# A change to a kernel

A Trainium2 kernel in Tile for eight cores. Each change is traced through the code before it is run; then its result is given, and at the end why.

## The inputs

From the reference program:

~~~python
kernel_name = 'mk_flamingo_gated_d1_seqx_r4_3c7e83'
~~~

The reference program's inputs, by name, type and shape, before any split over the cores:

~~~text
x: bfloat16 [16, 512, 256]
ctx_1024: bfloat16 [16, 1601, 256]
g_xattn: bfloat16 [1]
g_ffn: bfloat16 [1]
L0_xattn_Wq: bfloat16 [256, 256]
L0_xattn_bq: bfloat16 [256]
L0_xattn_Wk: bfloat16 [256, 256]
L0_xattn_bk: bfloat16 [256]
L0_xattn_Wv: bfloat16 [256, 256]
L0_xattn_bv: bfloat16 [256]
L0_xattn_Wo: bfloat16 [256, 256]
L0_xattn_bo: bfloat16 [256]
L0_ffn_gw1: bfloat16 [64, 256]
L0_ffn_gb1: bfloat16 [64]
L0_ffn_gw2: bfloat16 [8, 64]
L0_ffn_gb2: bfloat16 [8]
L0_ffn_qWm: bfloat16 [256, 256]
L0_ffn_qU: bfloat16 [8, 256, 16]
L0_ffn_qS: bfloat16 [8, 16]
L0_ffn_qV: bfloat16 [8, 16, 256]
L0_ffn_qb: bfloat16 [256]
L0_ffn_kWm: bfloat16 [256, 256]
L0_ffn_kU: bfloat16 [8, 256, 16]
L0_ffn_kS: bfloat16 [8, 16]
L0_ffn_kV: bfloat16 [8, 16, 256]
L0_ffn_kb: bfloat16 [256]
L0_ffn_vWm: bfloat16 [256, 256]
L0_ffn_vU: bfloat16 [8, 256, 16]
L0_ffn_vS: bfloat16 [8, 16]
L0_ffn_vV: bfloat16 [8, 16, 256]
L0_ffn_vb: bfloat16 [256]
L0_ffn_oWm: bfloat16 [256, 256]
L0_ffn_oU: bfloat16 [8, 256, 16]
L0_ffn_oS: bfloat16 [8, 16]
L0_ffn_oV: bfloat16 [8, 16, 256]
L0_ffn_ob: bfloat16 [256]
~~~

## The kernel

This version passes the check below. Lines that stand in the diff are not repeated here, as marked.

~~~python
import numpy as np
import concourse.tile as tile
import concourse.bass as bass
from concourse import mybir
F32 = mybir.dt.float32
# ... lines 6 to 17 stand in the diff
    pools = []
    def pool(name, bufs, space=None):
        cm = tc.tile_pool(name=name, bufs=bufs, space=space) if space else tc.tile_pool(name=name, bufs=bufs)
        p = cm.__enter__()
        pools.append(cm)
        return p
    const = pool("const", 1)
    big = pool("big", 1)
    work = pool("work", 2)
    small = pool("small", 2)
    pp = pool("pp", 4)
# ... lines 29 to 97 stand in the diff
        fw[p + "Wm"] = wload(f"L0_ffn_{p}Wm", nc.sync)
# ... lines 99 to 130 stand in the diff
            for par in range(2):
# ... lines 132 to 311 stand in the diff
        gr = small.tile([128, 1], F32, name="gr", tag="gr")
        nc.vector.reciprocal(gr[:], gsum[:])
# ... lines 314 to 320 stand in the diff
            wp = psm([128, 2, C], F32, "weff")
            for it in range(2):
                nc.tensor.matmul(wp[:, it, :], lhsT=fw[p + "V"][:, it * 128:(it + 1) * 128], rhs=ug[:], start=it == 0, stop=False, skip_group_check=True)
            for it in range(2):
                for ot in range(2):
# ... lines 326 to 369 stand in the diff
~~~

## The check

Each version is built for the chip and then run in the instruction-level simulator with its race detector on. The run must end, and the outputs must be finite and agree with the reference within bounds. A version can fail by a data race, a semaphore race, a deadlock, NaN or inf, wrong values, a read of memory that it has not written, or a refusal by the build. The simulator fills memory that was never written with NaN and refuses most reads of bytes that still belong to an earlier tile. Tile gives a tile its slot at its first write; tiles of one tag take their slots in the order in which the code first writes them, while other ready work may be reordered; a deadlock over slots is found when the kernel is built.

## Change 1, to the kernel above

~~~diff
--- before.py
+++ after.py
@@ -6,12 +6,46 @@
 BF = mybir.dt.bfloat16
 ALU = mybir.AluOpType
 ACTF = mybir.ActivationFunctionType
-AX = mybir.AxisListType
+ET = mybir.EngineType
 C, T, S, H, D = 256, 512, 1601, 16, 16
 E, R = 8, 16
 def input_shard_spec():
     ax = ("core_a", "core_b", "hbm")
     return {"x": (ax, None, None), "ctx_1024": (ax, None, None)}
+class Fill:
+    def __init__(self):
+        self.q = []
+        self.urgent = []
+        self.done = set()
+    def add(self, gen):
+        self.q.append(gen)
+    def step(self):
+        while self.q:
+            try:
+                tok = next(self.q[0])
+                if tok is not None:
+                    self.done.add(tok)
+                return True
+            except StopIteration:
+                self.q.pop(0)
+        return False
+    def ustep(self):
+        while self.urgent:
+            try:
+                tok = next(self.urgent[0])
+                if tok is not None:
+                    self.done.add(tok)
+                return True
+            except StopIteration:
+                self.urgent.pop(0)
+        return False
+    def ensure(self, tok):
+        while tok not in self.done:
+            if not self.ustep() and not self.step():
+                raise RuntimeError(f"no work left that makes {tok}")
+    def drain(self):
+        while self.step():
+            pass
 def kernel(tc, ins, outs):
     nc = tc.nc
     out = outs[0]
@@ -29,69 +63,76 @@
     ps_s = pool("ps_s", 2, bass.MemoryType.PSUM)
     ps_av = pool("ps_av", 1, bass.MemoryType.PSUM)
     ps_m = pool("ps_m", 1, bass.MemoryType.PSUM)
-    tab = np.zeros((128, 128 + 2 + 8 + 8), np.float32)
-    tab[:, :128] = np.eye(128)
-    pidx = np.arange(128)
-    tab[:, 128] = (pidx % 32) < 16
-    tab[:, 129] = (pidx % 32) >= 16
-    tab[pidx, 130 + pidx // 16] = 1.0
-    tab[:, 138:146] = np.arange(8)[None, :]
-    tabd = nc.inline_tensor(tab, name="ctab")
-    ctab = const.tile([128, 146], F32, name="ctab_sb")
-    nc.gpsimd.dma_start(out=ctab[:], in_=tabd[:, :])
-    ident = const.tile([128, 128], BF, name="ident")
-    nc.vector.tensor_copy(ident[:], ctab[:, 0:128])
-    parm = ctab[:, 128:130]
-    emask = ctab[:, 130:138]
-    iota8 = ctab[:, 138:146]
-    ones64 = const.tile([64, 128], F32, name="ones64")
-    nc.gpsimd.memset(ones64[:], 1.0)
-    neg1 = const.tile([128, 128], F32, name="neg1")
-    nc.gpsimd.memset(neg1[:], -1.0)
-    epst = const.tile([128, 1], F32, name="epst")
-    nc.gpsimd.memset(epst[:], 1e-5)
     def ld(eng, shape, src, name, dt=BF):
         t = const.tile(shape, dt, name=name)
         eng.dma_start(out=t[:], in_=src)
         return t
-    x_sb = []
-    ctx_sb = []
-    for b in range(2):
-        x_sb.append(big.tile([128, 4, C], BF, name=f"x{b}"))
-        ctx_sb.append(big.tile([128, 13, C], BF, name=f"ctx{b}"))
+    x_sb = [big.tile([128, 4, C], BF, name=f"x{b}") for b in range(2)]
+    ctx_sb = [big.tile([128, 13, C], BF, name=f"ctx{b}") for b in range(2)]
     def load_x(b, eng):
         eng.dma_start(out=x_sb[b][:], in_=ins["x"][b, :, :].rearrange("(m p) c -> p m c", p=128))
-    def load_ctx(b, chunks, eng):
-        for c0, c1 in chunks:
-            if c1 <= 12:
-                eng.dma_start(out=ctx_sb[b][:, c0:c1, :],
-                              in_=ins["ctx_1024"][b, c0 * 128:c1 * 128, :].rearrange("(k p) c -> p k c", p=128))
-            else:
-                eng.dma_start(out=ctx_sb[b][0:65, 12, :], in_=ins["ctx_1024"][b, 1536:1601, :])
+    def load_ctx(b, c0, c1, eng):
+        if c1 <= 12:
+            eng.dma_start(out=ctx_sb[b][:, c0:c1, :],
+                          in_=ins["ctx_1024"][b, c0 * 128:c1 * 128, :].rearrange("(k p) c -> p k c", p=128))
+        else:
+            eng.dma_start(out=ctx_sb[b][0:65, 12, :], in_=ins["ctx_1024"][b, 1536:1601, :])
     def wload(name, eng):
         return ld(eng, [128, 2, C], ins[name][:, :].rearrange("(t p) c -> p t c", p=128), name)
     def colload(name, eng):
         return ld(eng, [128, 2], ins[name][:].rearrange("(t p) -> p t", p=128), name)
     def bcast(name, n, eng):
         return ld(eng, [128, n], ins[name][:][None, :].to_broadcast([128, n]), name)
+    ident = const.tile([128, 128], BF, name="ident")
+    nc.gpsimd.memset(ident[:], 0.0)
+    nc.gpsimd.affine_select(out=ident[:], in_=ident[:], compare_op=ALU.not_equal, fill=1.0, base=0,
+                            pattern=[[-1, 128]], channel_multiplier=1)
+    epst = const.tile([128, 1], F32, name="epst")
+    nc.gpsimd.memset(epst[:], 1e-5)
+    tab = np.zeros((128, 2 + 8 + 8), np.float32)
+    pidx = np.arange(128)
+    tab[:, 0] = (pidx % 32) < 16
+    tab[:, 1] = (pidx % 32) >= 16
+    tab[pidx, 2 + pidx // 16] = 1.0
+    tab[:, 10:18] = np.arange(8)[None, :]
+    tabd = nc.inline_tensor(tab, name="ctab")
     load_x(0, nc.sync)
     Wq = wload("L0_xattn_Wq", nc.scalar)
+    load_ctx(0, 0, 4, nc.sync)
     Wk = wload("L0_xattn_Wk", nc.scalar)
-    load_ctx(0, [(0, 4)], nc.sync)
-    bq = colload("L0_xattn_bq", nc.gpsimd)
+    ctab = ld(nc.sync, [128, 18], tabd[:, :], "ctab_sb", F32)
+    bq = colload("L0_xattn_bq", nc.sync)
     Wv = wload("L0_xattn_Wv", nc.scalar)
-    load_ctx(0, [(4, 8), (8, 12), (12, 13)], nc.sync)
-    bvb = bcast("L0_xattn_bv", C, nc.gpsimd)
-    gx = bcast("g_xattn", 1, nc.gpsimd)
-    gf = bcast("g_ffn", 1, nc.gpsimd)
+    bvb = bcast("L0_xattn_bv", C, nc.sync)
+    parm = ctab[:, 0:2]
+    emask = ctab[:, 2:10]
+    iota8 = ctab[:, 10:18]
+    load_ctx(0, 4, 8, nc.sync)
+    load_ctx(0, 8, 12, nc.sync)
+    load_ctx(0, 12, 13, nc.sync)
+    ones64 = const.tile([64, 128], F32, name="ones64")
+    neg1 = const.tile([128, 128], F32, name="neg1")
+    kTs, vas = [], []
+    for b in range(2):
+        kTs.append(big.tile([128, 2, 1664], BF, name=f"kT{b}"))
+        vas.append(big.tile([128, 13, 8, 4, 16], BF, name=f"va{b}"))
+    fkTs = [big.tile([128, 2, T], BF, name=f"fkT{b}") for b in range(2)]
+    fvas = [big.tile([128, 4, 8, 4, 16], BF, name=f"fva{b}") for b in range(2)]
+    nc.gpsimd.memset(vas[0][:, 0:4, :, 1:3, :], 1.0)
+    nc.gpsimd.memset(vas[0][:, 4:13, :, 1:3, :], 1.0)
+    nc.gpsimd.memset(kTs[0][:, :, 1601:1664], 0.0)
+    load_x(1, nc.sync)
+    for c0 in (0, 4, 8, 12):
+        load_ctx(1, c0, min(c0 + 4, 12) if c0 < 12 else 13, nc.sync)
     Wo = wload("L0_xattn_Wo", nc.sync)
-    load_x(1, nc.sync)
-    load_ctx(1, [(0, 4), (4, 8), (8, 12), (12, 13)], nc.sync)
-    tgx = const.tile([128, 1], F32, name="tgx")
-    tgf = const.tile([128, 1], F32, name="tgf")
-    nc.scalar.activation(tgx[:], gx[:], ACTF.Tanh)
-    nc.scalar.activation(tgf[:], gf[:], ACTF.Tanh)
-    nc.scalar.preload_act_table_set("natural_log_exp_and_others")
+    gx = bcast("g_xattn", 1, nc.sync)
+    gf = bcast("g_ffn", 1, nc.sync)
+    nc.gpsimd.memset(vas[1][:, :, :, 1:3, :], 1.0)
+    nc.gpsimd.memset(kTs[1][:, :, 1601:1664], 0.0)
+    nc.gpsimd.memset(ones64[:], 1.0)
+    nc.gpsimd.memset(neg1[:], -1.0)
+    for b in range(2):
+        nc.gpsimd.memset(fvas[b][:, :, :, 1:3, :], 1.0)
     fw = {}
     fb = {}
     for p in "qkvo":
@@ -99,32 +140,29 @@
         fw[p + "V"] = ld(nc.sync, [128, C], ins[f"L0_ffn_{p}V"][:, :, :].rearrange("e r d -> (e r) d"), p + "V")
         u = const.tile([128, 2, E, R], BF, name=p + "U")
         for t in range(2):
-            nc.gpsimd.dma_start(out=u[:, t, :, :], in_=ins[f"L0_ffn_{p}U"][:, t * 128:(t + 1) * 128, :].rearrange("e p r -> p e r"))
+            nc.sync.dma_start(out=u[:, t, :, :], in_=ins[f"L0_ffn_{p}U"][:, t * 128:(t + 1) * 128, :].rearrange("e p r -> p e r"))
         fw[p + "U"] = u
-        fw[p + "S"] = ld(nc.gpsimd, [128, 1], ins[f"L0_ffn_{p}S"][:, :].rearrange("e r -> (e r)")[:, None], p + "S")
-    fb["q"] = colload("L0_ffn_qb", nc.gpsimd)
-    fb["v"] = bcast("L0_ffn_vb", C, nc.gpsimd)
+        fw[p + "S"] = ld(nc.sync, [128, 1], ins[f"L0_ffn_{p}S"][:, :].rearrange("e r -> (e r)")[:, None], p + "S")
+    fb["q"] = colload("L0_ffn_qb", nc.sync)
+    fb["v"] = bcast("L0_ffn_vb", C, nc.sync)
     gw1 = ld(nc.sync, [64, C], ins["L0_ffn_gw1"][:, :], "gw1")
     gw2 = ld(nc.sync, [8, 64], ins["L0_ffn_gw2"][:, :], "gw2")
-    gb1 = ld(nc.gpsimd, [64, 1], ins["L0_ffn_gb1"][:][:, None], "gb1")
-    gb2b = bcast("L0_ffn_gb2", 8, nc.gpsimd)
+    gb1 = ld(nc.sync, [64, 1], ins["L0_ffn_gb1"][:][:, None], "gb1")
+    gb2b = bcast("L0_ffn_gb2", 8, nc.sync)
     def psm(shape, dt, name):
         return ps_m.tile(shape, dt, name=name, tag="m")
-    def wtrans(W, name):
-        pt = psm([128, 2, C], BF, f"pt_{name}")
+    man = tc.manual_schedule(engines={ET.PE, ET.Activation, ET.DVE})
+    man.__enter__()
+    nc.scalar.preload_act_table_set("natural_log_exp_and_others")
+    def evac(dst, src, act):
+        if act:
+            nc.scalar.activation(dst, src, ACTF.Copy)
+        else:
+            nc.vector.tensor_copy(dst, src)
+    def wtrans(W, pt):
         for it in range(2):
             for ot in range(2):
                 nc.tensor.transpose(pt[:, it, ot * 128:(ot + 1) * 128], W[:, ot, it * 128:(it + 1) * 128], ident[:])
-        return pt
-    def wt_sb(W, name):
-        pt = wtrans(W, name)
-        w = const.tile([128, 2, C], BF, name=f"{name}T")
-        nc.vector.tensor_copy(w[:], pt[:])
-        return w
-    def col_f32(b, name):
-        f = const.tile([128, 2], F32, name=name)
-        nc.vector.tensor_copy(f[:], b[:])
-        return f
     def masked_wo(pt, bias_name, pl, name):
         w = pl.tile([128, 2, 2, C], BF, name=name)
         for t in range(2):
@@ -132,180 +170,277 @@
                 nc.vector.tensor_scalar(w[:, t, par, :], pt(t), parm[:, par:par + 1], None, op0=ALU.mult)
         nc.sync.dma_start(out=w[0:1, 0, 1, :], in_=ins[bias_name][:][None, :])
         return w
-    def layernorm(src, b, tagp):
+    def ln_stats(src, st, mv, ms):
+        for m in ms:
+            nc.vector.bn_stats(st[:, m, :], src[:, m, :])
+        for m in ms:
+            nc.vector.bn_aggr(mv[:, m, :], st[:, m, :])
+    def ln_rstd(mv, rstd):
+        nc.scalar.activation(rstd[:], mv[:, :, 1], ACTF.Ln, bias=epst[:], scale=1.0)
+        nc.scalar.activation(rstd[:], rstd[:], ACTF.Exp, scale=-0.5)
+    def ln_apply(xn, src, mv, rstd, m):
+        nc.vector.tensor_scalar(xn[:, m, :], src[:, m, :], mv[:, m, 0:1], rstd[:, m:m + 1], op0=ALU.subtract, op1=ALU.mult)
+    def xn_trans(xn, pt, ms):
+        for m in ms:
+            for ct in range(2):
+                nc.tensor.transpose(pt[:, ct, m * 128:(m + 1) * 128], xn[:, m, ct * 128:(ct + 1) * 128], ident[:])
+    def proj_mm(p, WT, t, rhs, c0, n):
+        for ct in range(2):
+            nc.tensor.matmul(p, lhsT=WT[:, ct, t * 128:(t + 1) * 128], rhs=rhs[:, ct, c0:c0 + n], start=ct == 0, stop=ct == 1)
+    def q_evac(qm, p, bias, t, par):
+        nc.vector.tensor_scalar(qm[:, t, par, :], p, bias[:, t:t + 1], parm[:, par:par + 1], op0=ALU.add, op1=ALU.mult)
+    def v_mm(p, srcT, WT, kt, n):
+        for ct in range(2):
+            nc.tensor.matmul(p, lhsT=srcT[:, ct, kt * 128:kt * 128 + n], rhs=WT[:, ct, :], start=ct == 0, stop=ct == 1)
+    def v_evac(va, kt, p, bias, n):
+        nc.vector.tensor_tensor(va[:n, kt, :, 0:4:3, :], p.rearrange("p (i a d) -> p i a d", a=2, d=16),
+                                bias[:n].rearrange("p (i a d) -> p i a d", a=2, d=16), op=ALU.add)
+    def new_ln(tagp):
         st = small.tile([128, 4, 6], F32, name=f"st{tagp}", tag="st")
         mv = small.tile([128, 4, 2], F32, name=f"mv{tagp}", tag="mv")
+        rstd = small.tile([128, 4], F32, name=f"rstd{tagp}", tag="rstd")
+        xn = work.tile([128, 4, C], BF, name=f"xn{tagp}", tag="xn")
+        xnT = work.tile([128, 2, T], BF, name=f"xnT{tagp}", tag="xnT")
+        return st, mv, rstd, xn, xnT
+    def new_qm(tagp):
+        return work.tile([128, 2, 2, T], BF, name=f"qm{tagp}", tag="qm")
+    WT = {k: const.tile([128, 2, C], BF, name=f"{k}T") for k in ("Wq", "Wk", "Wv")}
+    bqf = const.tile([128, 2], F32, name="bqf")
+    qms = {}
+    ctxT = [work.tile([128, 2, 1664], BF, name=f"ctxT{b}", tag="ctxT", bufs=1) for b in range(1)]
+    def kw(kt):
+        return 65 if kt == 12 else 128
+    def ctx_trans(b, c0, pt):
+        for kt in range(c0, min(c0 + 4, 13)):
+            n = kw(kt)
+            for ct in range(2):
+                nc.tensor.transpose(pt[:, ct, (kt - c0) * 128:(kt - c0) * 128 + n], ctx_sb[b][:n, kt, ct * 128:(ct + 1) * 128], ident[:n, :n])
+    def ctx_trans_evac(b, c0, pt, dst, act=False):
+        w = sum(kw(kt) for kt in range(c0, min(c0 + 4, 13)))
+        evac(dst[:, :, c0 * 128:c0 * 128 + w], pt[:, :, :w], act)
+        return w
+    sA = ps_s.tile([128, 3, T], F32, name="sA", tag="s")
+    sB = ps_s.tile([128, 3, T], F32, name="sB", tag="s")
+    sAb = [sA[:, i, :].bitcast(BF) for i in range(3)]
+    sBb = [sB[:, i, :].bitcast(BF) for i in range(3)]
+    w3 = [a[:, 0:512].rearrange("p (t c) -> p t c", t=2) for a in sAb]
+    qm0 = new_qm("c0")
+    qms[("c", 0)] = qm0
+    st0, mv0, rstd0, xn0, xnT0 = new_ln("c0")
+    ctxT0 = ctxT[0]
+    pxT = sBb[0].rearrange("p (t c) -> p t c", t=2)
+    pcT = psm([128, 2, T], BF, "pcT")
+    ln_stats(x_sb[0], st0, mv0, range(4))
+    ln_rstd(mv0, rstd0)
+    wtrans(Wq, w3[0])
+    evac(WT["Wq"][:], w3[0], True)
+    ctx_trans(0, 0, pcT)
+    evac(ctxT0[:, :, 0:512], pcT[:], True)
+    wtrans(Wk, w3[1])
+    evac(WT["Wk"][:], w3[1], True)
+    pk = ps_av.tile([128, T], F32, name="pk", tag="av")
+    proj_mm(pk[:], WT["Wk"], 0, ctxT0, 0, 512)
+    evac(kTs[0][:, 0, 0:512], pk[:], True)
+    for m in range(4):
+        ln_apply(xn0, x_sb[0], mv0, rstd0, m)
+    xn_trans(xn0, pxT, range(4))
+    nc.vector.tensor_copy(bqf[:], bq[:])
+    evac(xnT0[:, 0, :], pxT[:, 0, :], False)
+    evac(xnT0[:, 1, :], pxT[:, 1, :], True)
+    proj_mm(sB[:, 1, :], WT["Wq"], 0, xnT0, 0, T)
+    q_evac(qm0, sB[:, 1, :], bqf, 0, 0)
+    wtrans(Wv, w3[2])
+    evac(WT["Wv"][:], w3[2], False)
+    F = Fill()
+    def k_step(WTk, srcT, kT, t, c0, w):
+        p = psm([128, T], F32, "kp")
+        proj_mm(p[:, :w], WTk, t, srcT, c0, w)
+        nc.vector.tensor_copy(kT[:, t, c0:c0 + w], p[:, :w])
+    def v_step(WTv, srcT, va, bias, kts, nw):
+        p = psm([128, 2, C], F32, "vp")
+        for i, kt in enumerate(kts):
+            v_mm(p[:nw(kt), i, :], srcT, WTv, kt, nw(kt))
+        for i, kt in enumerate(kts):
+            v_evac(va, kt, p[:nw(kt), i, :], bias, nw(kt))
+    def chunk_gen(b, cT, c0, first_done=False, k_ts=(0, 1)):
+        kts = list(range(c0, min(c0 + 4, 13)))
+        w = sum(kw(kt) for kt in kts)
+        if not first_done:
+            pt = psm([128, 2, T], BF, "ctp")
+            ctx_trans(b, c0, pt)
+            ctx_trans_evac(b, c0, pt, cT)
+            yield
+            for t in k_ts:
+                k_step(WT["Wk"], cT, kTs[b], t, c0 * 128, w)
+                yield ("k", b, t, c0 // 4)
+        for i in range(0, len(kts), 2):
+            v_step(WT["Wv"], cT, vas[b], bvb, kts[i:i + 2], kw)
+            for kt in kts[i:i + 2]:
+                F.done.add(("v", b, kt))
+            yield
+    def prep_c0():
+        for c0 in (0, 4, 8, 12):
+            yield from chunk_gen(0, ctxT0, c0, first_done=c0 == 0, k_ts=(0,))
+        q_evac_step(0, 1)
+        yield ("q", "c", 0, 0, 1)
+        for c0 in (0, 4, 8, 12):
+            w = sum(kw(kt) for kt in range(c0, min(c0 + 4, 13)))
+            k_step(WT["Wk"], ctxT0, kTs[0], 1, c0 * 128, w)
+            yield ("k", 0, 1, c0 // 4)
+        q_step(qm0, xnT0, WT["Wq"], bqf, 1)
+        for par in range(2):
+            F.done.add(("q", "c", 0, 1, par))
+        yield
+    def q_evac_step(t, par):
+        p = psm([128, T], F32, "qp")
+        proj_mm(p[:], WT["Wq"], t, xnT0, 0, T)
+        q_evac(qm0, p[:], bqf, t, par)
+    def q_step(qm, xnT, WTq, bias, t):
+        p = psm([128, T], F32, "qp")
+        proj_mm(p[:], WTq, t, xnT, 0, T)
+        for par in range(2):
+            q_evac(qm, p[:], bias, t, par)
+    def ln_gen(src, L):
+        st, mv, rstd, xn, xnT = L
         for m in range(4):
-            nc.vector.bn_stats(st[:, m, :], src[:, m, :])
-            nc.vector.bn_aggr(mv[:, m, :], st[:, m, :])
-        rstd = small.tile([128, 4], F32, name=f"rstd{tagp}", tag="rstd")
-        nc.scalar.activation(rstd[:], mv[:, :, 1], ACTF.Ln, bias=epst[:], scale=1.0)
-        nc.scalar.activation(rstd[:], rstd[:], ACTF.Exp, scale=-0.5)
-        xn = work.tile([128, 4, C], BF, name=f"xn{tagp}", tag="xn")
-        for m in range(4):
-            nc.vector.tensor_scalar(xn[:, m, :], src[:, m, :], mv[:, m, 0:1], rstd[:, m:m + 1], op0=ALU.subtract, op1=ALU.mult)
-        pt = psm([128, 2, T], BF, f"xnTp{tagp}")
-        for m in range(4):
-            for ct in range(2):
-                nc.tensor.transpose(pt[:, ct, m * 128:(m + 1) * 128], xn[:, m, ct * 128:(ct + 1) * 128], ident[:])
-        xnT = work.tile([128, 2, T], BF, name=f"xnT{tagp}", tag="xnT")
-        nc.vector.tensor_copy(xnT[:], pt[:])
-        return xnT, mv, rstd
-    def qproj(xnT, WT, bias, tagp):
-        qm = work.tile([128, 2, 2, T], BF, name=f"qm{tagp}", tag="qm")
+            ln_stats(src, st, mv, [m])
+            yield
+        ln_rstd(mv, rstd)
+        yield
+        for m in range(0, 4, 2):
+            ln_apply(xn, src, mv, rstd, m)
+            ln_apply(xn, src, mv, rstd, m + 1)
+            yield
+        pt = psm([128, 2, T], BF, "xnTp")
+        xn_trans(xn, pt, range(4))
+        evac(xnT[:], pt[:], False)
+        yield
+    def prep_c1():
+        L = new_ln("c1")
+        yield from ln_gen(x_sb[1], L)
+        qm = new_qm("c1")
+        qms[("c", 1)] = qm
         for t in range(2):
-            p = psm([128, T], F32, f"qp{tagp}{t}")
-            for ct in range(2):
-                nc.tensor.matmul(p[:], lhsT=WT[:, ct, t * 128:(t + 1) * 128], rhs=xnT[:, ct, :], start=ct == 0, stop=ct == 1)
-            for par in range(2):
-                nc.vector.tensor_scalar(qm[:, t, par, :], p[:], bias[:, t:t + 1], parm[:, par:par + 1], op0=ALU.add, op1=ALU.mult)
-        return qm
-    def kproj(srcT, WT, kT, c0, n):
-        for t in range(2):
-            p = psm([128, n], F32, "kp")
-            for ct in range(2):
-                nc.tensor.matmul(p[:], lhsT=WT[:, ct, t * 128:(t + 1) * 128], rhs=srcT[:, ct, c0:c0 + n], start=ct == 0, stop=ct == 1)
-            nc.vector.tensor_copy(kT[:, t, c0:c0 + n], p[:])
-    def vproj(srcT, WT, bias, va, kt, n):
-        p = psm([128, C], F32, "vp")
+            q_step(qm, L[4], WT["Wq"], bqf, t)
+            F.done.add(("q", "c", 1, t, 0))
+            F.done.add(("q", "c", 1, t, 1))
+            yield
+        cT = work.tile([128, 2, 1664], BF, name="ctxT1", tag="ctxT", bufs=1)
+        for c0 in (0, 4, 8, 12):
+            yield from chunk_gen(1, cT, c0)
+    UT = {}
+    WoT = []
+    consts = {}
+    def prep_weights():
+        tg = const.tile([128, 2], F32, name="tg")
+        e2 = const.tile([128, 2], F32, name="e2")
+        nc.scalar.activation(e2[:, 0:1], gx[:], ACTF.Exp, scale=2.0)
+        nc.scalar.activation(e2[:, 1:2], gf[:], ACTF.Exp, scale=2.0)
+        nc.vector.tensor_scalar(e2[:], e2[:], 1.0, None, op0=ALU.add)
+        nc.vector.reciprocal(e2[:], e2[:])
+        nc.vector.tensor_scalar(tg[:], e2[:], -2.0, 1.0, op0=ALU.mult, op1=ALU.add)
+        consts["tgx"] = tg[:, 0:1]
+        consts["tgf"] = tg[:, 1:2]
+        yield
+        pt = psm([128, 2, C], BF, "pt_Wo")
+        wtrans(Wo, pt)
+        WoT.append(masked_wo(lambda t: pt[:, t, :], "L0_xattn_bo", const, "WoT"))
+        yield
+        gw1T = const.tile([128, 2, 64], F32, name="gw1T")
+        pt = psm([128, 2, 64], BF, "gw1p")
         for ct in range(2):
-            nc.tensor.matmul(p[:n], lhsT=srcT[:, ct, kt * 128:kt * 128 + n], rhs=WT[:, ct, :], start=ct == 0, stop=ct == 1)
-        v3 = "p (i a d) -> p a i d"
-        for par in range(2):
-            nc.vector.tensor_tensor(va[:n, kt, par, :, par, :], p[:n].rearrange(v3, a=2, d=16)[:, par],
-                                    bias[:n].rearrange(v3, a=2, d=16)[:, par], op=ALU.add)
-    shuf = [[16 + (i % 16) for i in range(32)], [i % 16 for i in range(32)]]
-    def attention(qm, kT, va, nkt, last, tagp):
-        on = work.tile([128, 2, 2, T], BF, name=f"on{tagp}", tag="on")
-        for t in range(2):
-            for par in range(2):
-                av = ps_av.tile([128, T], F32, name="av", tag="av")
-                units = [(kt, j) for kt in range(nkt) for j in range(4)]
-                for u0 in range(0, len(units), 3):
-                    us = units[u0:u0 + 3]
-                    n = len(us)
-                    s = ps_s.tile([128, 3, T], F32, name="s", tag="s")
-                    for u, (kt, j) in enumerate(us):
-                        r = slice(32 * j, 32 * j + 32)
-                        nc.tensor.matmul(s[:, u, :], lhsT=kT[r, t, kt * 128:kt * 128 + 128], rhs=qm[r, t, par, :], start=True, stop=True)
-                    pt = pp.tile([128, 3, T], BF, name="p", tag="p")
-                    nc.scalar.activation(pt[:, :n, :], s[:, :n, :], ACTF.Exp, scale=0.25)
-                    for u, (kt, j) in enumerate(us):
-                        rows = last if kt == nkt - 1 else 128
-                        i = 4 * t + j
-                        nc.tensor.matmul(av[32 * j:32 * j + 32, :], lhsT=va[:rows, kt, par, i, :, :].rearrange("p a d -> p (a d)"),
-                                         rhs=pt[:rows, u, :], start=kt == 0, stop=kt == nkt - 1)
-                xo = work.tile([128, T], F32, name="xo", tag="xo")
-                nc.vector.tensor_copy(xo[:], av[:])
-                ro = work.tile([128, T], F32, name="ro", tag="ro")
-                nc.vector.stream_shuffle(ro[:], xo[:], shuf[par])
-                rc = work.tile([128, T], F32, name="rc", tag="rc")
-                nc.vector.reciprocal(rc[:], ro[:])
-                nc.vector.tensor_tensor(on[:, t, par, :], xo[:], rc[:], op=ALU.mult)
-        return on
-    def outproj(on, w, dst, tg, res):
+            nc.tensor.transpose(pt[:, ct, :], gw1[:, ct * 128:(ct + 1) * 128], ident[:64, :64])
+        nc.vector.tensor_copy(gw1T[:], pt[:])
+        consts["gw1T"] = gw1T
+        yield
+        gw2T = const.tile([64, 8], F32, name="gw2T")
+        pt = psm([64, 8], BF, "gw2p")
+        nc.tensor.transpose(pt[:], gw2[:], ident[:8, :8])
+        nc.vector.tensor_copy(gw2T[:], pt[:])
+        consts["gw2T"] = gw2T
+        yield
+        for p in "qkvo":
+            pt = psm([128, C], BF, "utp")
+            for t in range(2):
+                nc.tensor.transpose(pt[:, t * 128:(t + 1) * 128], fw[p + "U"][:, t].rearrange("p e r -> p (e r)"), ident[:])
+            UT[p] = const.tile([128, C], BF, name=f"UT{p}")
+            nc.vector.tensor_scalar(UT[p][:], pt[:], fw[p + "S"][:], None, op0=ALU.mult)
+            yield
+        qbf = const.tile([128, 2], F32, name="qbf")
+        nc.vector.tensor_copy(qbf[:], fb["q"][:])
+        gb1f = const.tile([64, 1], F32, name="gb1f")
+        nc.vector.tensor_copy(gb1f[:], gb1[:])
+        consts["qbf"] = qbf
+        consts["gb1f"] = gb1f
+        yield
+    x2 = [big.tile([128, 4, C], F32, name=f"x2_{b}") for b in range(2)]
+    y = [big.tile([128, 4, C], BF, name=f"y{b}") for b in range(2)]
+    fWoT = {}
+    ons = {}
+    def outproj_gen(b):
+        on = ons[("c", b)]
         for m in range(4):
             p = psm([128, C], F32, "op")
             k = 0
             for t in range(2):
                 for par in range(2):
-                    nc.tensor.matmul(p[:], lhsT=on[:, t, par, m * 128:(m + 1) * 128], rhs=w[:, t, par, :], start=k == 0, stop=k == 3)
+                    nc.tensor.matmul(p[:], lhsT=on[:, t, par, m * 128:(m + 1) * 128], rhs=WoT[0][:, t, par, :], start=k == 0, stop=k == 3)
                     k += 1
-            nc.vector.scalar_tensor_tensor(dst[:, m, :], p[:], tg[:], res[:, m, :], op0=ALU.mult, op1=ALU.add)
-    WqT = wt_sb(Wq, "Wq")
-    bqf = col_f32(bq, "bqf")
-    xnT, _, _ = layernorm(x_sb[0], 0, "c0")
-    qm_c = {0: qproj(xnT, WqT, bqf, "c0")}
-    WkT = wt_sb(Wk, "Wk")
-    WvT = None
-    WoT = None
-    x2 = {}
-    def prep_ctx(b):
-        nonlocal WvT
-        ctxT = work.tile([128, 2, 1664], BF, name=f"ctxT{b}", tag="ctxT", bufs=1)
-        kT = work.tile([128, 2, 1664], BF, name=f"kT{b}", tag="kT")
-        va = work.tile([128, 13, 2, 8, 2, 16], BF, name=f"va{b}", tag="va")
-        nc.gpsimd.memset(kT[:, :, 1601:1664], 0.0)
-        nc.gpsimd.memset(va[:], 1.0)
-        for c0 in range(0, 13, 4):
-            kts = range(c0, min(c0 + 4, 13))
-            w = sum(65 if kt == 12 else 128 for kt in kts)
-            pt = psm([128, 2, T], BF, "ctp")
-            for kt in kts:
-                n = 65 if kt == 12 else 128
-                for ct in range(2):
-                    nc.tensor.transpose(pt[:, ct, (kt - c0) * 128:(kt - c0) * 128 + n], ctx_sb[b][:n, kt, ct * 128:(ct + 1) * 128], ident[:n, :n])
-            nc.vector.tensor_copy(ctxT[:, :, c0 * 128:c0 * 128 + w], pt[:, :, :w])
-            kproj(ctxT, WkT, kT, c0 * 128, w)
-            if WvT is None:
-                WvT = wt_sb(Wv, "Wv")
-            for kt in kts:
-                vproj(ctxT, WvT, bvb, va, kt, 65 if kt == 12 else 128)
-        return kT, va
-    kT0, va0 = prep_ctx(0)
-    on = {}
-    on[0] = attention(qm_c[0], kT0, va0, 13, 65, "c0")
-    xnT, _, _ = layernorm(x_sb[1], 1, "c1")
-    qm_c[1] = qproj(xnT, WqT, bqf, "c1")
-    kT1, va1 = prep_ctx(1)
-    ptw = wtrans(Wo, "Wo")
-    WoT = masked_wo(lambda t: ptw[:, t, :], "L0_xattn_bo", const, "WoT")
-    UT = {}
-    gw1T = const.tile([128, 2, 64], F32, name="gw1T")
-    pt = psm([128, 2, 64], BF, "gw1p")
-    for ct in range(2):
-        nc.tensor.transpose(pt[:, ct, :], gw1[:, ct * 128:(ct + 1) * 128], ident[:64, :64])
-    nc.vector.tensor_copy(gw1T[:], pt[:])
-    gw2T = const.tile([64, 8], F32, name="gw2T")
-    pt = psm([64, 8], BF, "gw2p")
-    nc.tensor.transpose(pt[:], gw2[:], ident[:8, :8])
-    nc.vector.tensor_copy(gw2T[:], pt[:])
-    for p in "qkvo":
-        pt = psm([128, C], BF, "utp")
-        for t in range(2):
-            nc.tensor.transpose(pt[:, t * 128:(t + 1) * 128], fw[p + "U"][:, t].rearrange("p e r -> p (e r)"), ident[:])
-        UT[p] = const.tile([128, C], BF, name=f"UT{p}")
-        nc.vector.tensor_scalar(UT[p][:], pt[:], fw[p + "S"][:], None, op0=ALU.mult)
-    qbf = col_f32(fb["q"], "qbf")
-    gb1f = const.tile([64, 1], F32, name="gb1f")
-    nc.vector.tensor_copy(gb1f[:], gb1[:])
-    def ffn_prep(b):
-        xnT, mv, rstd = layernorm(x2[b], b, f"f{b}")
+            nc.vector.scalar_tensor_tensor(x2[b][:, m, :], p[:], consts["tgx"], x_sb[b][:, m, :], op0=ALU.mult, op1=ALU.add)
+            yield
+    def ffn_gen(b):
+        L = new_ln(f"f{b}")
+        st, mv, rstd, xn, xnT = L
+        yield from outproj_gen(b)
+        src = x2[b]
+        for m in range(4):
+            ln_stats(src, st, mv, [m])
+            yield
+        ln_rstd(mv, rstd)
         mr = small.tile([128, 4], F32, name="mr", tag="mr")
         nc.vector.tensor_tensor(mr[:], mv[:, :, 0], rstd[:], op=ALU.mult)
+        yield
         pl = psm([128, 2], F32, "pool")
         for ct in range(2):
             for m in range(4):
-                nc.tensor.matmul(pl[:, ct:ct + 1], lhsT=x2[b][:, m, ct * 128:(ct + 1) * 128], rhs=rstd[:, m:m + 1], start=m == 0, stop=False)
+                nc.tensor.matmul(pl[:, ct:ct + 1], lhsT=src[:, m, ct * 128:(ct + 1) * 128], rhs=rstd[:, m:m + 1], start=m == 0, stop=False)
             for m in range(4):
                 nc.tensor.matmul(pl[:, ct:ct + 1], lhsT=neg1[:], rhs=mr[:, m:m + 1], start=False, stop=m == 3)
         pooled = small.tile([128, 2], F32, name="pooled", tag="pooled")
         nc.vector.tensor_scalar(pooled[:], pl[:], 1.0 / T, None, op0=ALU.mult)
+        ln_apply(xn, src, mv, rstd, 0)
+        yield
         hp = psm([64, 1], F32, "hp")
         for ct in range(2):
-            nc.tensor.matmul(hp[:], lhsT=gw1T[:, ct, :], rhs=pooled[:, ct:ct + 1], start=ct == 0, stop=ct == 1)
+            nc.tensor.matmul(hp[:], lhsT=consts["gw1T"][:, ct, :], rhs=pooled[:, ct:ct + 1], start=ct == 0, stop=ct == 1)
         hr = small.tile([64, 1], F32, name="hr", tag="hr")
-        nc.vector.tensor_scalar(hr[:], hp[:], gb1f[:], 0.0, op0=ALU.add, op1=ALU.max)
+        nc.vector.tensor_scalar(hr[:], hp[:], consts["gb1f"][:], 0.0, op0=ALU.add, op1=ALU.max)
         hb = small.tile([64, 128], F32, name="hb", tag="hb")
         nc.vector.tensor_scalar(hb[:], ones64[:], hr[:], None, op0=ALU.mult)
+        ln_apply(xn, src, mv, rstd, 1)
+        yield
         lp = psm([128, 8], F32, "lp")
-        nc.tensor.matmul(lp[:], lhsT=hb[:], rhs=gw2T[:], start=True, stop=True)
+        nc.tensor.matmul(lp[:], lhsT=hb[:], rhs=consts["gw2T"][:], start=True, stop=True)
         lg = small.tile([128, 8], F32, name="lg", tag="lg")
         nc.vector.tensor_tensor(lg[:], lp[:], gb2b[:], op=ALU.add)
         v8 = small.tile([128, 8], F32, name="v8", tag="v8")
         nc.vector.max(v8[:], lg[:])
+        nv = small.tile([128, 1], F32, name="nv", tag="nv")
+        nc.vector.tensor_scalar(nv[:], v8[:, 0:1], -1.0, None, op0=ALU.mult)
         i8 = small.tile([128, 8], mybir.dt.uint32, name="i8", tag="i8")
         nc.vector.max_index(i8[:], v8[:], lg[:])
         i8f = small.tile([128, 8], F32, name="i8f", tag="i8f")
         nc.vector.tensor_copy(i8f[:], i8[:])
-        nv = small.tile([128, 1], F32, name="nv", tag="nv")
-        nc.vector.tensor_scalar(nv[:], v8[:, 0:1], -1.0, None, op0=ALU.mult)
-        ex = small.tile([128, 8], F32, name="ex", tag="ex")
-        nc.scalar.activation(ex[:], lg[:], ACTF.Exp, bias=nv[:])
         m0 = small.tile([128, 8], F32, name="m0", tag="m0")
         nc.vector.tensor_scalar(m0[:], iota8, i8f[:, 0:1], None, op0=ALU.is_equal)
         mk = small.tile([128, 8], F32, name="mk", tag="mk")
         nc.vector.scalar_tensor_tensor(mk[:], iota8, i8f[:, 1:2], m0[:], op0=ALU.is_equal, op1=ALU.add)
+        ln_apply(xn, src, mv, rstd, 2)
+        yield
+        ex = small.tile([128, 8], F32, name="ex", tag="ex")
+        nc.scalar.activation(ex[:], lg[:], ACTF.Exp, bias=nv[:])
+        ln_apply(xn, src, mv, rstd, 3)
+        yield
         ge = small.tile([128, 8], F32, name="ge", tag="ge")
         gsum = small.tile([128, 1], F32, name="gsum", tag="gsum")
         nc.vector.scalar_tensor_tensor(ge[:], ex[:], 1.0, mk[:], op0=ALU.mult, op1=ALU.mult, accum_out=gsum[:])
@@ -314,7 +449,13 @@
         gm = small.tile([128, 8], F32, name="gm", tag="gm")
         gate = small.tile([128, 1], F32, name="gate", tag="gate")
         nc.vector.scalar_tensor_tensor(gm[:], ge[:], gr[:], emask, op0=ALU.mult, op1=ALU.mult, accum_out=gate[:])
-        WT = {}
+        pt = psm([128, 2, T], BF, "xnTp")
+        xn_trans(xn, pt, range(4))
+        evac(xnT[:], pt[:], False)
+        yield
+        W = {}
+        qm = new_qm(f"f{b}")
+        qms[("s", b)] = qm
         for p in "qkvo":
             ug = work.tile([128, C], BF, name="ug", tag="ug")
             nc.vector.tensor_scalar(ug[:], UT[p][:], gate[:], None, op0=ALU.mult)
@@ -326,44 +467,188 @@
                     nc.tensor.matmul(wp[:, it, ot * 128:(ot + 1) * 128], lhsT=fw[p + "Wm"][:, ot, it * 128:(it + 1) * 128], rhs=ident[:],
                                      start=False, stop=it == 1 and ot == 1, skip_group_check=True)
             if p == "o":
-                WT[p] = masked_wo(lambda t: wp[:, t, :], "L0_ffn_ob", work, f"fWoT{b}")
-            else:
-                WT[p] = work.tile([128, 2, C], BF, name=f"fW{p}T{b}", tag=f"fW{p}T")
-                nc.vector.tensor_copy(WT[p][:], wp[:])
-        qm = qproj(xnT, WT["q"], qbf, f"f{b}")
-        kT = work.tile([128, 2, T], BF, name=f"fkT{b}", tag="fkT")
-        kproj(xnT, WT["k"], kT, 0, T)
-        va = work.tile([128, 4, 2, 8, 2, 16], BF, name=f"fva{b}", tag="fva")
-        nc.gpsimd.memset(va[:], 1.0)
-        for kt in range(4):
-            vproj(xnT, WT["v"], fb["v"], va, kt, 128)
-        return qm, kT, va, WT["o"]
-    def cross_finish(b):
-        x2[b] = big.tile([128, 4, C], F32, name=f"x2_{b}")
-        outproj(on[b], WoT, x2[b], tgx, x_sb[b])
-    cross_finish(0)
-    on[1] = attention(qm_c[1], kT1, va1, 13, 65, "c1")
-    f0 = ffn_prep(0)
-    y = [big.tile([128, 4, C], BF, name=f"y{b}") for b in range(2)]
-    every = [big.tile([128, 8, 4, C], BF, name=f"every{b}") for b in range(2)]
-    def send(b):
-        with tc.collective(replica_groups=[list(range(8))], shared_outs=[every[b][:]], sems=1) as cc:
+                fWoT[b] = masked_wo(lambda t: wp[:, t, :], "L0_ffn_ob", work, f"fWoT{b}")
+                yield ("fwo", b)
+                continue
+            W[p] = work.tile([128, 2, C], BF, name=f"fW{p}T{b}", tag=f"fW{p}T")
+            nc.vector.tensor_copy(W[p][:], wp[:])
+            yield
+            if p == "q":
+                for t in range(2):
+                    q_step(qm, xnT, W["q"], consts["qbf"], t)
+                    F.done.add(("q", "s", b, t, 0))
+                    F.done.add(("q", "s", b, t, 1))
+                    yield
+            if p == "k":
+                for t in range(2):
+                    k_step(W["k"], xnT, fkTs[b], t, 0, T)
+                    yield ("fk", b, t)
+            if p == "v":
+                for k0 in (0, 2):
+                    v_step(W["v"], xnT, fvas[b], fb["v"], [k0, k0 + 1], lambda kt: 128)
+                    for kt in (k0, k0 + 1):
+                        F.done.add(("fv", b, kt))
+                    yield
+    class Unit:
+        __slots__ = ("kind", "b", "t", "par", "kt", "j", "q0", "w", "blk", "first", "last")
+    def units_of(kind, b, qchunks):
+        nkt = 13 if kind == "c" else 4
+        res = []
+        for q0, w in qchunks:
+            for t in range(2):
+                for par in range(2):
+                    blk = dict(kind=kind, b=b, t=t, par=par, q0=q0, w=w, av=None)
+                    for kt in range(nkt):
+                        for j in range(4):
+                            u = Unit()
+                            u.kind, u.b, u.t, u.par, u.kt, u.j, u.q0, u.w, u.blk = kind, b, t, par, kt, j, q0, w, blk
+                            u.first = kt == 0
+                            u.last = kt == nkt - 1
+                            res.append(u)
+        return res
+    def groups_of(units):
+        gs, cur, used = [], [], 0
+        w = units[0].w
+        per = 3 * (T // w)
+        for u in units:
+            if u.w != w or len(cur) == per:
+                gs.append((w, cur))
+                cur, w = [], u.w
+                per = 3 * (T // w)
+            cur.append(u)
+        gs.append((w, cur))
+        return gs
+    groups = groups_of(units_of("c", 0, [(0, T)]) + units_of("c", 1, [(0, T)])
+                       + units_of("s", 0, [(0, T)]) + units_of("s", 1, [(0, 256), (256, 256)]))
+    def need_S(u):
+        if u.kind == "c":
+            if not (u.b == 0 and u.t == 0 and u.kt < 4):
+                F.ensure(("k", u.b, u.t, u.kt // 4))
+            if not (u.b == 0 and u.t == 0 and u.par == 0):
+                F.ensure(("q", "c", u.b, u.t, u.par))
+        else:
+            F.ensure(("q", "s", u.b, u.t, u.par))
+            F.ensure(("fk", u.b, u.t))
+    live = {}
+    def emit_S(g):
+        w, us = groups[g]
+        s = ps_s.tile([128, 3, T], F32, name="s", tag="s")
+        sv = s[:].rearrange("p b (h w) -> p (b h) w", w=w)
+        for u in us:
+            need_S(u)
+        nb = T // w
+        for i, u in enumerate(us):
+            kT = kTs[u.b] if u.kind == "c" else fkTs[u.b]
+            r = slice(32 * u.j, 32 * u.j + 32)
+            nc.tensor.matmul(sv[:, i, :], lhsT=kT[r, u.t, u.kt * 128:u.kt * 128 + 128],
+                             rhs=qms[(u.kind, u.b)][r, u.t, u.par, u.q0:u.q0 + w], start=True, stop=True)
+        pt = pp.tile([128, 3, T], BF, name="p", tag="p")
+        pv = pt[:].rearrange("p b (h w) -> p (b h) w", w=w)
+        nc.scalar.activation(pv[:, :len(us), :], sv[:, :len(us), :], ACTF.Exp, scale=0.25)
+        live[g] = pv
+    def fin_gen(blk, xo):
+        w, t, par = blk["w"], blk["t"], blk["par"]
+        nb = w // 32
+        t1 = work.tile([128, T], F32, name="t1", tag="t1")
+        nc.vector.transpose(t1[:, :w], xo[:, :w])
+        yield
+        rc = small.tile([128, 16], F32, name="rc", tag="rc")
+        dcol = 16 if par == 0 else 0
+        nc.vector.reciprocal(rc[:, :nb], t1[:, :w].rearrange("p (n r) -> p n r", r=32)[:, :, dcol])
+        ro = work.tile([128, T], F32, name="ro", tag="ro")
+        nc.vector.transpose(ro[:, :w].rearrange("p (n r) -> p n r", r=32), rc[:, :nb][:, :, None].to_broadcast([128, nb, 32]))
+        yield
+        nc.vector.tensor_tensor(ons[(blk["kind"], blk["b"])][:, t, par, blk["q0"]:blk["q0"] + w], xo[:, :w], ro[:, :w], op=ALU.mult)
+        if blk.get("after"):
+            blk["after"]()
+        yield ("on", blk["kind"], blk["b"], blk["q0"], t, par)
+    def emit_AV(g):
+        w, us = groups[g]
+        pv = live.pop(g)
+        for i, u in enumerate(us):
+            blk = u.blk
+            F.ensure(("v" if u.kind == "c" else "fv", u.b, u.kt))
+            if blk["av"] is None:
+                blk["av"] = ps_av.tile([128, T], F32, name="av", tag="av")
+                if (u.kind, u.b) not in ons:
+                    ons[(u.kind, u.b)] = work.tile([128, 2, 2, T], BF, name=f"on{u.kind}{u.b}", tag="on")
+            rows = kw(u.kt) if u.kind == "c" else 128
+            va = vas[u.b] if u.kind == "c" else fvas[u.b]
+            nc.tensor.matmul(blk["av"][32 * u.j:32 * u.j + 32, :w],
+                             lhsT=va[:rows, u.kt, 4 * u.t + u.j, 2 * u.par:2 * u.par + 2, :].rearrange("p a d -> p (a d)"),
+                             rhs=pv[:rows, i, :], start=u.first, stop=u.last)
+            if u.last and u.j == 3:
+                while F.ustep():
+                    pass
+                xo = work.tile([128, T], F32, name="xo", tag="xo")
+                nc.vector.tensor_copy(xo[:, :w], blk["av"][:, :w])
+                F.urgent.append(fin_gen(blk, xo))
+    def self_out(b, q0, w, key=None):
+        key = q0 if key is None else key
+        on = ons[("s", b)]
+        p = psm([128, 2, C], F32, "op2")
+        m0 = q0 // 128
+        nm = w // 128
+        k = 0
+        for t in range(2):
+            for par in range(2):
+                F.ensure(("on", "s", b, key, t, par))
+                for m in range(nm):
+                    nc.tensor.matmul(p[:, m, :], lhsT=on[:, t, par, (m0 + m) * 128:(m0 + m + 1) * 128], rhs=fWoT[b][:, t, par, :],
+                                     start=k == 0 and m == 0, stop=k == 3 and m == nm - 1, skip_group_check=True)
+                k += 1
+        for m in range(nm):
+            nc.vector.scalar_tensor_tensor(y[b][:, m0 + m, :], p[:, m, :], consts["tgf"], x2[b][:, m0 + m, :], op0=ALU.mult, op1=ALU.add)
+    def send(b, m0, m1):
+        n = m1 - m0
+        ev = big.tile([128, 8, n, C], BF, name=f"every{b}_{m0}")
+        with tc.collective(replica_groups=[list(range(8))], shared_outs=[ev[:]], sems=1) as cc:
             (recv,) = cc.sems
-            cc.remote_dma_broadcast_einops(every[b][:].rearrange("p r m c -> p r (m c)"), y[b][:].rearrange("p m c -> p (m c)"),
+            cc.remote_dma_broadcast_einops(ev[:].rearrange("p r m c -> p r (m c)"), y[b][:, m0:m1, :].rearrange("p m c -> p (m c)"),
                                            remote_sem=recv, repeat="R p f -> S p R f")
-            cc.wait_inc(recv, 16, acquire=[every[b][:]])
-        ov = out[:, :, :].rearrange("(r l) (m p) c -> l r p m c", l=2, p=128)
-        for r in range(8):
-            nc.sync.dma_start(out=ov[b, r], in_=every[b][:, r])
-    def self_attn(b, f):
-        qm, kT, va, wo = f
-        o = attention(qm, kT, va, 4, 128, f"f{b}")
-        outproj(o, wo, y[b], tgf, x2[b])
-    self_attn(0, f0)
-    cross_finish(1)
-    f1 = ffn_prep(1)
-    send(0)
-    self_attn(1, f1)
-    send(1)
+            cc.wait_inc(recv, 16, acquire=[ev[:]])
+        ov = out[:, :, :].rearrange("(r l) (m p) c -> l m p r c", l=2, p=128)
+        for m in range(n):
+            nc.sync.dma_start(out=ov[b, m0 + m], in_=ev[:, :, m, :])
+    F.add(prep_c0())
+    F.add(prep_c1())
+    F.add(prep_weights())
+    F.ensure(("v", 0, 1))
+    G = len(groups)
+    emit_S(0)
+    emit_S(1)
+    sent0 = False
+    for g in range(G):
+        u0 = groups[g][1][0]
+        prev = groups[g - 1][1][0] if g else u0
+        if u0.kind == "c" and u0.b == 1 and prev.b == 0:
+            pending_f0 = True
+        if g + 2 < G:
+            emit_S(g + 2)
+        emit_AV(g)
+        F.ustep()
+        F.step()
+        if u0.kind == "s" or (u0.b == 0 and g < 20):
+            F.step()
+        if ("on", "c", 0, 0, 1, 1) in F.done and "f0" not in F.done:
+            F.done.add("f0")
+            F.add(ffn_gen(0))
+        if ("on", "c", 1, 0, 1, 1) in F.done and "f1" not in F.done:
+            F.done.add("f1")
+            F.add(ffn_gen(1))
+        if ("on", "s", 0, 0, 1, 1) in F.done and "o0" not in F.done:
+            F.done.add("o0")
+            self_out(0, 0, 256, 0)
+            self_out(0, 256, 256, 0)
+            send(0, 0, 4)
+        if ("on", "s", 1, 0, 1, 1) in F.done and "o1" not in F.done:
+            F.done.add("o1")
+            self_out(1, 0, 256)
+            send(1, 0, 2)
+    while F.ustep():
+        pass
+    self_out(1, 256, 256)
+    send(1, 2, 4)
+    man.__exit__(None, None, None)
     for cm in reversed(pools):
         cm.__exit__(None, None, None)
~~~

### Trace

1. The hunks, in order.
 - A `Fill` work queue replaces straight-line preparation.
 - Constants and loads are reordered. `ctab` shrinks to 18 columns and `ident` comes from `affine_select`.
 - `kTs`, `vas`, `fkTs` and `fvas` move to `big`, and V gets the layout `[.., 8, 4, 16]`.
 - PE, Activation and DVE become manually ordered.
 - The prologue uses `sA`, `sB`, `pcT` and `pk` in PSUM.
 - Generators use the one-slot tag `m`.
 - The softmax denominator now goes through two DVE transposes.
 - Score groups use `sv`, with widths 512 and, for self-attention of b=1, 256.
 - The send is split into `every0_0`, `every1_0` and `every1_2`.

2. Does SBUF still hold it? The total is near the limit, so bytes per partition are needed.
 - `big`: x 4096, ctx 13312, kT 13312, va 26624, fkT 4096, fva 8192, x2 8192, y 4096, every 32768. Sum 114688.
 - `work`: xn 4096, xnT 4096, qm 8192, ctxT 6656, xo, t1 and ro 12288, on 8192, ug 1024, fWoT up to 8192, the three fW tags 6144. Sum 58880.
 - `pp` is 12288. `const`, padded to 32, is about 23552. `small` is about 1248 × 2 = 2496.
 - The total is 211904 against about 208 KiB, so it fits by about 1 KiB. PSUM is 2×3 + 1 + 1 = 8 banks, exactly all of them.

3. Is the V layout right? `v_evac` writes `0:4:3`, that is slots 0 and 3, and the memsets write ones in `1:3`. AV reads `2 * u.par:2 * u.par + 2`: par 0 gets value then ones, par 1 gets ones then value. `kt` 12 reads only 65 rows, all of them written. Closed by the slice in `emit_AV`.

4. Are denominators taken from the right place? For par 0 the ones rows are 16 to 31 of each quadrant. After a 32×32 block transpose, column `dcol = 16` of block n at partition c holds the denominator of query 32n+c. Transposing the broadcast `rc` puts it on all 32 rows of column 32n+c. For par 1, row 0 holds the denominator, so row 0 of `on` becomes 1 and meets the bias row that `masked_wo` puts in `w[0:1, 0, 1, :]`. The values agree.

5. Can the one-slot `m` tag lock up? Each generator finishes writing and reading its tile before a `yield`. `self_out` is different: `F.ensure` sits between its matmuls. For b=0 it runs only after `("on", "s", 0, 0, 1, 1)`, the last of its blocks, so every ensure is a no-op. The first half of b=1 is guarded likewise, and the second follows `while F.ustep()`. No other `m` tile is opened inside.

6. Do the other tags cycle?
 - `qm` runs c0, c1, f0, f1 over two slots. `ffn_gen(0)` is queued after c0's outputs, so all reads of c0's `qm` are already emitted.
 - `on` for s0 needs c0's, read by `outproj_gen(0)` earlier in the same generator that makes s0's Q.
 - `ctxT1` is first written after `prep_c0` is exhausted.
 - `av` is one slot. Its copy to `xo` is emitted before the next block's first AV matmul.
 - Score slot g+2 needs exp(g), which depends on S(g), emitted earlier. No cycle appears.

7. Is every token produced? K for b=0, t=0, chunk 0 is made in the prologue and exempted in `need_S`. Chunks 1 to 3 and t=1 come from `prep_c0`. Units number 208 + 208 + 64 = 480, so 160 groups of three. `f0` has about 69 groups of c1 to run in, and `f1` about 21 groups of s0 with two steps each. `fWoT[b]` is the generator's last product, right after V. The remaining steps of the s groups cover it before `self_out`.

8. Do shared banks lose partial sums? `v_step` closes i=0 before i=1 starts. `self_out` starts only at k=0, m=0, so m=1 overwrites cleared bits and both then accumulate. In `emit_AV` each j owns one quadrant of the `av` bank. These are sound under the Trainium skill's PSUM rule that a start clears bits over the bank and the written quadrants, not data.

9. Which scores share a bank? At w=512, `sv[:, i, :]` is one whole 2 KiB bank per unit, so j=0, 1, 2 of group 0 write banks 0, 1, 2. Group 1 begins with j=3, again one bank each. The next use of a bank waits for the exp that read it.

10. The middle case is `units_of("s", 1, [(0, 256), (256, 256)])`. Here w=256, `per = 3 * (512 // 256)` = 6, and the view `"p b (h w) -> p (b h) w"` puts i=0 and i=1 in halves of bank 0, 2 and 3 in bank 1, 4 and 5 in bank 2. The first such group, g=160, has kt 0 j=0..3, then kt 1 j=0,1.
 - i=0 uses `r = slice(0, 32)`, i=1 uses `slice(32, 64)`. Both have K=32, both write all 128 partitions, so they share every quadrant of bank 0.
 - i=2 and i=3 use rows 64 and 96 into bank 1; i=4 and 5 use rows 0 and 32 into bank 2.
 - The last group of the 128 units has two left, j=2 and 3, again in one bank.

11. Is there an order between i=0 and i=1? Both are on PE with nothing between them. The Trainium skill, on TensorE tiling, says matmuls on different row groups run concurrently, starting about 4 ns apart. Program order of completion therefore does not keep the streams apart.

12. Could disjoint columns save it? The Trainium skill's PSUM page says different row tiles may not access one bank at the same time and that software must synchronise them. It reports a collision error for such pairs in one bank and quadrant from four fp32 columns. Here there are 256. Tile gives two PE instructions queue order only, and `manual_schedule` adds no wait in the printed lines. The suspicion stands.

13. Remaining places.
 - `tgx` from 1 − 2/(1+e^{2g}) equals tanh.
 - `affine_select` keeps zeros off the diagonal and fills 1.0 on it.
 - DVE and ACT both read the `pxT` bank, but Tile orders two engines on one bank.
 - `ov[b, m0 + m]` has axes p, r, c, matching `ev[:, :, m, :]`.
 - The second half of `y[1]` is written beside a send of the first half, on disjoint bytes.

14. Forecast: the dataflow, space and slots hold. The fault met first is in the first 256-wide score group of b=1, where neighbouring units in different row tiles write one PSUM bank with nothing ordering them. It occurs on every schedule, since the PE order is fixed. It should be reported as a PSUM bank conflict. The remaining doubt is whether the detector models row tiles as concurrent.

Verdict before the run: it fails with a data race (chance of passing: 30 in 100).

### Result

The version failed with a data race.

~~~text
concourse.bass_interp.WorkerRaceCondition: Worker process crashed during simulation: 1 (exit code 1), 2 (exit code 1), 3 (exit code 1), 4 (exit code 1), 5 (exit code 1), 6 (exit code 1), 7 (exit code 1), 8 (exit code 1)
Worker 1 raised bass_rust.PsumBankConflict: PSUM bank conflict (core 0): PE WRITE(s_2536) and the earlier PE WRITE(s_2536) both use PSUM bank 3, partitions 0-31, and nothing orders them: the earlier instruction is PE instruction #2582 and engine PE is only synchronized with PE instructions through #2562. PSUM collision: two Tensor Engine matmuls from different row tiles (stationary operands at SBUF partitions 0 and 32, tiling mode 32x128) write the same PSUM bank quadrant (partitions 0-127 and 0-127) without ordering. The PE array runs different row tiles of one tiling mode concurrently; on tr [cut]
Prior Instruction I-2537 :  PE Matmult wait:S[Activation_88]>=176 out=[dt.float32@s_2536_set:[[1536, 128], [1, 256]]] in=[dt.bfloat16@qmf1_2354_set:[[2048, 32], [1, 256]], dt.bfloat16@fkT1_153_set:[[1024, 32], [1, 128]]] start_tensor_calc=True stop_tensor_calc=True tile_size=(32, 128) tile_position=(0, 0) ldweights=False  layer=timed_kernel
Current Instruction I-2538 :  PE Matmult out=[dt.float32@s_2536_set+256:[[1536, 128], [1, 256]]] in=[dt.bfloat16@qmf1_2354_set+65536:[[2048, 32], [1, 256]], dt.bfloat16@fkT1_153_set+32768:[[1024, 32], [1, 128]]] start_tensor_calc=True stop_tensor_calc=True tile_size=(32, 128) tile_position=(32, 0) ldweights=False  layer=timed_kernel
Prior Instruction Traceback:
File "kernel.py", line 627, in kernel
emit_S(g + 2)
File "kernel.py", line 543, in emit_S
nc.tensor.matmul(sv[:, i, :], lhsT=kT[r, u.t, u.kt * 128:u.kt * 128 + 128],
~~~

## Trying a fix

Steps 10 to 12 found it: I-2537 and I-2538 are i=0 and i=1 of g=160, row tiles 0 and 32, writing `s_2536` and `s_2536+256` in PSUM bank 3. Units sharing a bank need one j or an order beyond the PE queue; here `units_of` is to pair neighbouring kt values. The message is cut.

~~~diff
--- before.py
+++ after.py
@@ -499,6 +499,6 @@
                 for par in range(2):
                     blk = dict(kind=kind, b=b, t=t, par=par, q0=q0, w=w, av=None)
-                    for kt in range(nkt):
-                        for j in range(4):
+                    for k0 in range(0, nkt, T // w):
+                        for j, kt in [(j, kt) for j in range(4) for kt in range(k0, min(k0 + T // w, nkt))]:
                             u = Unit()
                             u.kind, u.b, u.t, u.par, u.kt, u.j, u.q0, u.w, u.blk = kind, b, t, par, kt, j, q0, w, blk
~~~

At w=256 each block has 16 units and each group 6, both even, so every bank holds one j and queue order suffices. At w=512 the order is unchanged. Each quadrant of `av` still receives kt 0 to 3 in order, and kt 3, j 3 stays last. No tile or group is added. The main risk is an unseen fault in `self_out` or the three sends, which the first stop hid; their slots and byte ranges appear sound. Chance of passing: 82 in 100.

The patched version passed the check.

The check passed, so `self_out` and the three sends, which the first stop had hidden, hold in the simulator; the patched version was not run on a chip. The patch cures the fault: both halves of each score bank now use one row tile, and PE queue order suffices there. It gives up only the old order of units in the 256-wide blocks. Six units per exp, the query halves and the split send stay. The printed code shows no other place to mend.

## Why change 1 failed

The rule that decides the case comes from the Trainium skill's PSUM page: TensorE writes from different row tiles of one tiling mode must not hit one bank and quadrant unordered. Before the change, `s[:, u, :]` gave each unit a whole bank, so neighbours with different j never met in one. A chip would be harmed: the page measures error 1004 for such pairs at four or more fp32 columns, and here there are 256.

The trace in hindsight. The forecast was right. Steps 10 to 12 decided it, and the pair forecast for g=160, i=0 and i=1, is the pair reported.

The result settles the doubt in step 14: the detector does model row tiles as concurrent.

The patched version keeps the space, slots and `Fill` order, so the closures in steps 2, 5, 6 and 7 held in that run. Step 7's claim that remaining steps "cover it" was an estimate. No second fault showed.

To carry over. When a change packs several narrow matmul outputs into one PSUM bank, list the stationary operand's start partition for each neighbour in the bank: different row tiles of one tiling mode that write one quadrant there need an order beyond the PE queue.
